# Four-layer graph network forward pass, sparse path with dense fallback

A Trainium2 kernel in Tile, and a series of changes to it. Each change is traced through the code, then its result is given.

`sparse_layers` computes four graph layers over 2708 nodes of 512 features, in 22 blocks of up to 128 rows, and `dense_layers` runs under `tc.If(n_over > 0)` when a block needs more node tiles than `ROOM` gives it. In layer 3 the first `WHOLE3` blocks are summed by `whole_tile(j)`, which adds source block `j` to one PSUM tile per block in `whole`, while the blocks of `order3` use rows gathered by indirect DMA and the packed adjacency. The TensorEngine forms the sums, the Scalar and Vector engines split the operands and normalise, and Tile generates the semaphores between them. `finish3` collects up to two blocks in `moments`, normalises them together and stores their rows of `out`. Inside the `order3` loop `due` gathers `ROOM[b]` per block and each `whole_tile` call spends `FETCHES3` of it.

## The inputs

The reference program's inputs, by name, type and shape:

~~~text
x: float32 [2708, 512]
adj: float32 [2708, 2708]
L0_gnn_W: float32 [512, 512]
L0_gnn_b: float32 [512]
L2_gnn_W_sa: float32 [512, 512]
L2_gnn_a_sa: float32 [1, 1024]
L2_gnn_W_gcnb: float32 [512, 512]
L2_gnn_b_gcnb: float32 [512]
L2_gnn_Wa: float32 [1, 1024]
L2_gnn_ba: float32 [1]
L2_gnn_Wb: float32 [1, 1024]
L2_gnn_bb: float32 [1]
L3_gnn_weight: float32 [512, 512]
~~~

## The kernel

This version passes the check below. Parts that the changes do not touch are left out, as marked.

~~~python
from contextlib import ExitStack, contextmanager
import concourse.bass as bass
import concourse.tile as tile
from concourse import mybir
from concourse.masks import make_identity
from concourse._compat import with_exitstack
F32 = mybir.dt.float32
F32R = mybir.dt.float32r
BF16 = mybir.dt.bfloat16
F16 = mybir.dt.float16
I32 = mybir.dt.int32
AF = mybir.ActivationFunctionType
ALU = mybir.AluOpType
AX = mybir.AxisListType
PSUM = bass.MemoryType.PSUM
DRAM = bass.MemoryType.DRAM
P = 128
LN_EPS = 1e-5
HEAD_EPS = 1e-12
SUM_EPS = 1e-5
SLOPE = 0.01
MASKED = 1e30
WHOLE128 = 1.5 * 2.0**30
ROOM = (0, 9, 8, 7, 7, 6, 6, 6, 5, 5, 5, 5, 5, 4, 4, 4, 4, 4, 4, 4, 4, 1)
DIRECT = {1: (0, 1), 2: (0,), 3: (0,), 5: (0,), 8: (0,), 9: (0,),
          13: (0,), 14: (0,), 15: (0,), 16: (0,), 17: (0,)}
GROUPS = (
    (1,), (2, 3), (4, 5, 6), (7, 8, 9), (10, 11, 12), (13, 14, 15), (16, 17, 18), (19, 20), (21,),
)
WHOLE3 = 5
AHEAD3 = 5
FETCHES3 = 3
def over_partitions(row: bass.AP, n: int):
    return bass.AP(tensor=row.tensor, offset=row.offset, ap=[[0, P], [1, n]])
@with_exitstack
def dense_layers(
    ctx: ExitStack,
    tc: tile.TileContext,
    x: bass.AP,
    adj: bass.AP,
    adj_t: bass.AP,
    w0_t: bass.AP,
    b0: bass.AP,
    w_sa: bass.AP,
    a_sa: bass.AP,
    w_gcnb: bass.AP,
    b_gcnb: bass.AP,
    wa: bass.AP,
    ba: bass.AP,
    wb: bass.AP,
    bb: bass.AP,
    w3_t: bass.AP,
    out: bass.AP,
):
    nc = tc.nc
    N, D = x.shape
    KC = D // P
    NB = -(-N // P)
    W = 2 * P
    NG = -(-N // W)
    CH = 3
    NFULL = N // P
    AHEAD = 6
    PREP = 2
    def rows(b: int) -> int:
        return min(P, N - b * P)
    def width(g: int) -> int:
        return min(W, N - g * W)
    def blocks(g: int):
        return [b for b in (2 * g, 2 * g + 1) if b < NB]
# ... lines 71 to 73 left out
    NPART = len(parts)
    PER_LAYER = NG * NPART
    const = ctx.enter_context(tc.tile_pool(name="const", bufs=1))
    feat = ctx.enter_context(tc.tile_pool(name="feat", bufs=1))
    fa_ctx = ctx.enter_context(ExitStack())
    stream = ctx.enter_context(tc.tile_pool(name="stream", bufs=AHEAD + 1))
    work = ctx.enter_context(tc.tile_pool(name="work", bufs=2))
    small = ctx.enter_context(tc.tile_pool(name="small", bufs=4))
    ps_mm = ctx.enter_context(tc.tile_pool(name="ps_mm", bufs=6, space=PSUM))
    ps_sm = ctx.enter_context(tc.tile_pool(name="ps_sm", bufs=2, space=PSUM))
    fb = [feat.tile([P, D], F32, tag=f"fb{b}", name=f"fb{b}") for b in range(NB)]
    fc = [feat.tile([P, D], F32, tag=f"fc{b}", name=f"fc{b}") for b in range(NB)]
    fa_pool = fa_ctx.enter_context(tc.tile_pool(name="feat_a", bufs=1))
    fa = [fa_pool.tile([P, D], F32, tag=f"fa{b}", name=f"fa{b}") for b in range(NB)]
    ident = const.tile([P, P], F32, name="ident")
    make_identity(nc, ident)
    ident_b = const.tile([P, P], BF16, name="ident_b")
    nc.vector.tensor_copy(ident_b, ident)
    ones = const.tile([P, 1], F32, name="ones")
    nc.vector.memset(ones, 1.0)
    half = const.tile([P, NB], F32, name="half")
    nc.vector.memset(half, 0.5)
    neg_half = const.tile([P, 1], F32, name="neg_half")
    nc.vector.memset(neg_half, -0.5)
    b0_row = const.tile([P, D], F32, name="b0_row")
    nc.scalar.dma_start(b0_row, over_partitions(b0, D))
    bg_row = const.tile([P, D], F32, name="bg_row")
    nc.scalar.dma_start(bg_row, over_partitions(b_gcnb, D))
    ba_col = const.tile([P, 1], F32, name="ba_col")
    nc.scalar.dma_start(ba_col, over_partitions(ba, 1))
    bb_col = const.tile([P, 1], F32, name="bb_col")
    nc.scalar.dma_start(bb_col, over_partitions(bb, 1))
    row_sum = const.tile([P, NB], F32, name="row_sum")
    row_cnt = const.tile([P, NB], F32, name="row_cnt")
    dinv = const.tile([P, NB], F32, name="dinv")
    head = const.tile([P, NB], F32, name="head")
    rdeg = const.tile([P, NB], F32, name="rdeg")
    nc.vector.memset(row_sum, 1.0)
    nc.vector.memset(row_cnt, 1.0)
    cols = const.tile([P, NB, 6], F32, name="cols")
# ... lines 114 to 116 left out
    def load_until(k: int):
        while issued[0] <= min(k, 4 * PER_LAYER - 1):
# ... lines 119 to 122 left out
            t = stream.tile([P, CH, W], F32, tag="adj", name=f"adj{i}")
# ... lines 124 to 131 left out
    def run_layer(layer: int, products, prep, finish):
# ... lines 133 to 135 left out
        for k in range(PER_LAYER):
            for q in range(k, min(k + PREP, PER_LAYER - 1) + 1):
                if q not in ready:
                    load_until(base + q + (AHEAD - PREP))
                    ready[q] = prep(*divmod(q, NPART), chunk_of.pop(base + q))
            g, part = divmod(k, NPART)
            operands = ready.pop(k)
            if part == 0:
                acc = {
                    b: [ps_mm.tile([P, D], F32, tag="mm", name=f"l{layer}_{n}_{b}") for n in products]
# ... lines 146 to 164 left out
    def transposed(pool, src, b: int, dt, eye, name: str):
        m = rows(b)
        ps = ps_sm.tile([P, KC, P], dt, tag="sm", name=f"{name}p{b}")
        for k in range(KC):
            nc.tensor.transpose(ps[:, k, :m], src[:m, k * P : (k + 1) * P], eye[:m, :m])
        t = pool.tile([P, KC, P], dt, tag=name, name=f"{name}{b}", bufs=2)
        nc.scalar.copy(t[:, :, :m], ps[:, :, :m])
        return t
    def project(xt, b: int, weight, name: str):
        m = rows(b)
        ps = ps_mm.tile([P, D], F32, tag="mm", name=f"{name}{b}")
        for k in range(KC):
            nc.tensor.matmul(
                ps[:m, :], xt[:, k, :m], weight[:, k, :], start=(k == 0), stop=(k == KC - 1)
            )
        return ps
    def as_row(dst, src, name: str):
        for b0_ in range(0, NB, KC):
            ps = ps_sm.tile([P, KC * P], F32, tag="sm", name=f"{name}{b0_}")
# ... lines 184 to 191 left out
    def layernorm(dst, t, m: int, name: str):
        st = small.tile([P, 6], F32, tag="st", name=f"st_{name}")
        nc.vector.bn_stats(st[:m], t[:m])
        mv = small.tile([P, 2], F32, tag="mv", name=f"mv_{name}")
        nc.vector.bn_aggr(mv[:m], st[:m])
        rs = small.tile([P, 1], F32, tag="rs", name=f"rs_{name}")
# ... lines 198 to 202 left out
    def weights(dst, src):
        nc.scalar.dma_start(dst, src.rearrange("(k p) o -> p k o", p=P))
    with tc.tile_pool(name="pre0", bufs=1) as pre:
        w0 = pre.tile([P, KC, D], F32, name="w0")
        weights(w0, w0_t)
        for b in range(NB):
            m = rows(b)
            nc.scalar.dma_start(fb[b][:m], x[b * P : b * P + m, :])
            ar = pre.tile([P, N], F32, tag="arow", name=f"arow{b}", bufs=2)
# ... lines 212 to 230 left out
    def finish0(b, ps):
        m = rows(b)
        t = work.tile([P, D], F32, tag="t", name=f"t0_{b}")
        nc.vector.tensor_tensor(t[:m], ps[:m], fc[b][:m], op=ALU.add)
        nc.vector.scalar_tensor_tensor(
            t[:m], t[:m], dinv[:m, b : b + 1], fb[b][:m], op0=ALU.mult, op1=ALU.add
        )
        layernorm(fa[b], t, m, f"0_{b}")
    run_layer(0, ["y"], lambda g, part, a: [[(a, fc)]], finish0)
    with tc.tile_pool(name="l1", bufs=1) as l1:
        head_row = l1.tile([P, N], F32, name="head_row")
        as_row(head_row, lambda b: head[:, b : b + 1], "head_")
        def prep1(g, part, a):
            j0, nj, r = parts[part]
            w = width(g)
            inc = l1.tile([P, CH, W], F32, tag="inc", name=f"inc{g}_{part}", bufs=PREP + 2)
# ... lines 247 to 253 left out
        def finish1(b, ps):
            m = rows(b)
            t = work.tile([P, D], F32, tag="t", name=f"t1_{b}")
            nc.vector.scalar_tensor_tensor(
                t[:m], ps[:m], rdeg[:m, b : b + 1], fa[b][:m], op0=ALU.mult, op1=ALU.add
            )
            layernorm(fb[b], t, m, f"1_{b}")
        run_layer(1, ["e"], prep1, finish1)
    with tc.tile_pool(name="l2", bufs=1) as l2:
        sl_row = l2.tile([P, N], F32, name="sl_row")
        with tc.tile_pool(name="pre2", bufs=1) as pre:
            wsa = pre.tile([P, KC, D], F32, name="wsa")
            weights(wsa, w_sa)
            wg = pre.tile([P, KC, D], F32, name="wg")
            weights(wg, w_gcnb)
            a_rows = pre.tile([P, 2 * D], F32, name="a_rows")
            nc.scalar.dma_start(a_rows, over_partitions(a_sa, 2 * D))
            vrows = pre.tile([4 * KC, P], F32, name="vrows")
            nc.scalar.dma_start(vrows[: 2 * KC], wa.rearrange("o (c q) -> (o c) q", q=P))
            nc.scalar.dma_start(vrows[2 * KC :], wb.rearrange("o (c q) -> (o c) q", q=P))
            vec = pre.tile([P, 6, KC], F32, name="vec")
            pv = ps_sm.tile([P, KC * P], F32, tag="sm", name="pv")
            nc.tensor.transpose(pv[:, : 4 * KC], vrows, ident[: 4 * KC, : 4 * KC])
            nc.vector.tensor_copy(vec[:, 0:4, :].rearrange("p t k -> p (t k)"), pv[:, : 4 * KC])
            for s in range(2):
                for k in range(KC):
                    scr = work.tile([P, D], F32, tag="t", name=f"scr{s}_{k}")
# ... lines 281 to 284 left out
            for b in range(NB):
# ... lines 286 to 289 left out
                pc = ps_sm.tile([P, KC * P], F32, tag="sm", name=f"pc{b}")
# ... lines 291 to 300 left out
        with tc.tile_pool(name="main2", bufs=2) as main:
            sums = {}
            def prep2(g, part, a):
# ... lines 304 to 306 left out
                if part == 0:
                    sums[g] = [
                        main.tile([P, W], F32, tag=f"sum_{n}", name=f"sum_{n}{g}") for n in "eab"
                    ]
                se, sa, sb = sums[g]
                z = main.tile([P, CH, W], F32, tag="z", name=f"z{g}_{part}", bufs=2)
# ... lines 313 to 319 left out
                e = main.tile([P, CH, W], F32, tag="e", name=f"e{g}_{part}", bufs=PREP + 2)
# ... lines 321 to 339 left out
            def finish2(b, p_b, p_a):
                m = rows(b)
                g, ib = divmod(b, 2)
                pc = ps_sm.tile([P, KC * P], F32, tag="sm", name=f"ps2_{b}")
# ... lines 344 to 347 left out
                att = small.tile([P, 4], F32, tag="att", name=f"att{b}")
# ... lines 349 to 355 left out
                t = work.tile([P, D], F32, tag="t", name=f"t2_{b}")
# ... lines 357 to 368 left out
    l3 = ctx.enter_context(tc.tile_pool(name="l3", bufs=1))
    xw = [l3.tile([P, D], F32R, tag=f"xw{b}", name=f"xw{b}") for b in range(NB)]
    with tc.tile_pool(name="pre3", bufs=1) as pre:
        bw = pre.tile([P, KC, D], BF16, name="bw")
        for k in range(KC):
            w3 = pre.tile([P, D], F32, tag="w3", name=f"w3_{k}")
            nc.scalar.dma_start(w3, w3_t[k * P : (k + 1) * P, :])
            neg = pre.tile([P, D], F32, tag="neg", name=f"neg{k}")
# ... lines 377 to 380 left out
        for b in range(NB):
            m = rows(b)
            bx = pre.tile([P, D], BF16, tag="bx", name=f"bx{b}", bufs=2)
# ... lines 384 to 387 left out
    def prep3(g, part, a):
# ... lines 389 to 391 left out
        hi = l3.tile([P, CH, W], F32R, tag="hi", name=f"hi{g}_{part}", bufs=PREP + 2)
        lo = l3.tile([P, CH, W], F32R, tag="lo", name=f"lo{g}_{part}", bufs=PREP + 2)
# ... lines 394 to 398 left out
    def finish3(b, ps):
        m = rows(b)
        t = work.tile([P, D], F32, tag="t", name=f"t3_{b}")
        nc.vector.scalar_tensor_tensor(
            t[:m], ps[:m], 0.0, fb[b][:m], op0=ALU.max, op1=ALU.add
        )
        o = work.tile([P, D], F32, tag="o", name=f"o{b}")
        layernorm(o, t, m, f"3_{b}")
        nc.scalar.dma_start(out[b * P : b * P + m, :], o[:m])
    run_layer(3, ["o"], prep3, finish3)
@with_exitstack
def sparse_layers(ctx, tc, x, adj, adj_t, w0_t, b0, w_sa, a_sa, w_gcnb, b_gcnb, wa, ba, wb, bb, w3_t,
                  out, over):
    nc = tc.nc
    N, D = x.shape
    KC = D // P
    NB = -(-N // P)
    PAD = N
    FW = D + 4
    def rows(b: int) -> int:
        return min(P, N - b * P)
    def direct(b: int):
        return tuple(range(NB)) if b == 0 else DIRECT.get(b, ())
    def tiles(b: int) -> int:
        return len(direct(b)) + ROOM[b]
    const = ctx.enter_context(tc.tile_pool(name="s_const", bufs=1))
    feat = ctx.enter_context(tc.tile_pool(name="s_feat", bufs=1))
    small = ctx.enter_context(tc.tile_pool(name="s_small", bufs=4))
    dram = ctx.enter_context(tc.tile_pool(name="s_dram", bufs=1, space=DRAM))
    f = [feat.tile([P, FW], F32, tag=f"f{b}", name=f"f{b}") for b in range(NB)]
    f0_other = feat.tile([P, FW], F32, tag="f0_other", name="f0_other")
    first = [f[0], f0_other]
    packed = [feat.tile([P, NB, P], F32, tag="a0", name="a0")] + [
        feat.tile([P, tiles(b), rows(b)], F32, tag=f"a{b}", name=f"a{b}") for b in range(1, NB)
    ]
    index_of = {
        g[0]: const.tile([P, sum(ROOM[b] for b in g)], I32, tag=f"i{g[0]}", name=f"i{g[0]}")
# ... lines 436 to 441 left out
    y_rows = dram.tile([PAD + P, D], F32, tag="y_rows", name="y_rows")
    x1_rows = dram.tile([PAD + P, D], F32, tag="x1_rows", name="x1_rows")
    x2_rows = dram.tile([PAD + P, FW], F32, tag="x2_rows", name="x2_rows")
    xw_rows = dram.tile([PAD + P, D], F16, tag="xw_rows", name="xw_rows")
    ident = const.tile([P, P], F32, name="s_ident")
    make_identity(nc, ident)
    ones = const.tile([P, 1], F32, name="s_ones")
    nc.vector.memset(ones, 1.0)
    ones_b = const.tile([P, 1], BF16, name="s_ones_b")
    nc.vector.memset(ones_b, 1.0)
    neg_half = const.tile([P, 1], F32, name="s_neg_half")
    nc.vector.memset(neg_half, -0.5)
    row_sum = const.tile([P, NB], F32, name="s_row_sum")
    nc.vector.memset(row_sum, 1.0)
    dinv = const.tile([P, NB], F32, name="s_dinv")
    rdeg = const.tile([P, NB], F32, name="s_rdeg")
    found = const.tile([P, NB], F32, name="s_found")
    nc.vector.memset(found, 0.0)
    dia = const.tile([P, NB], F32, name="s_dia")
    dia_own = const.tile([P, NB], F32, name="s_dia_own")
    nc.vector.memset(dia_own, 0.0)
    dia_pos = const.tile([P, NB], F32, name="s_dia_pos")
    own0 = const.tile([P, NB], F32, name="s_own0")
    own1 = const.tile([P, NB], F32, name="s_own1")
    head0_row = const.tile([P, P], F32, name="s_head0_row")
    vl_row = const.tile([P, D], F32, name="s_vl_row")
    for t in (*f, f0_other):
        nc.vector.memset(t[:, D + 1 :], 0.0)
    def own_by_itself(b: int) -> bool:
        return b not in direct(b)
    def gathered(pool, dst_w: int, src, b: int, i: int, dtype=F32):
        t = pool.tile([P, FW if dst_w > D else D], dtype, tag="xg", name=f"xg{b}_{i}")
        nc.gpsimd.indirect_dma_start(
            out=t[:, :dst_w], out_offset=None, in_=src[:, :],
            in_offset=bass.IndirectOffsetOnAxis(ap=index[b][:, i : i + 1], axis=0),
        )
        return t
    @contextmanager
    def in_order():
# ... lines 481 to 485 left out
        for i in traced[start:]:
            if i.engine in ahead:
                tc.add_manual_dep(
# ... lines 489 to 495 left out
    def rsqrt_of(dst, v, m: int, n: int, name: str):
        r = small.tile([P, 2, 4], F32, tag="rsqs", name=f"rsqs_{name}")
        r0, r1 = r[:m, 0, :n], r[:m, 1, :n]
        nc.scalar.activation(r0, v, AF.Sqrt)
        newton(dst, v, r0, r1, n)
# ... lines 501 to 509 left out
    def layernorm(dst, t, m: int, name: str, on_pool: bool = False, on_act: bool = False):
        st = small.tile([P, 6], F32, tag="st", name=f"st_{name}")
        nc.vector.bn_stats(st[:m], t[:m])
        mv = small.tile([P, 2], F32, tag="mv", name=f"mv_{name}")
        nc.vector.bn_aggr(mv[:m], st[:m])
        rs = small.tile([P, 2], F32, tag="rs", name=f"rs_{name}")
# ... lines 516 to 531 left out
    ps_mm = l01_ps.enter_context(tc.tile_pool(name="s_ps_mm", bufs=2, reuse_waits="tile", space=PSUM))
    l0_ps = ctx.enter_context(ExitStack())
    ps_t = l0_ps.enter_context(
        tc.tile_pool(name="s_ps_t", bufs=1, side="right", reuse_waits="tile", space=PSUM)
    )
    ps_s = l0_ps.enter_context(
        tc.tile_pool(name="s_ps_s", bufs=1, side="right", reuse_waits="tile", space=PSUM)
    )
    l01 = ctx.enter_context(ExitStack())
    heads = l01.enter_context(tc.tile_pool(name="s_heads", bufs=1, reuse_waits="tile"))
    head_row = heads.tile([P, N], F32, name="s_head_row")
    with tc.tile_pool(name="s_pre", bufs=1) as pre:
        TM = max(ROOM)
        TS = max(sum(ROOM[b] for b in g) for g in GROUPS)
        GM = max(len(g) for g in GROUPS)
        NT = NB + 3
        CUT = (NB // 2) * P
        arows = {}
        row_sums = pre.tile([P, NB, 2], F32, name="s_row_sums")
        def place_of_x(b: int):
            return f[b] if b else first[1]
        def load(b: int):
            m = rows(b)
            arows[b] = []
            for c0, c1 in ((0, CUT), (CUT, N)):
                ar = pre.tile([P, CUT], F32, tag="arow", name=f"arow{b}_{c0}", bufs=4)
                nc.sync.dma_start(ar[:m, : c1 - c0], adj[b * P : b * P + m, c0:c1])
                arows[b].append(ar[:m, : c1 - c0])
        def load_x(b: int):
            m = rows(b)
            nc.sync.dma_start(place_of_x(b)[:m, :D], x[b * P : b * P + m, :])
            nc.sync.dma_start(packed[0][:m, b, :], adj_t[b * P : b * P + m, 0:P])
# ... lines 564 to 567 left out
        w0 = pre.tile([P, KC, D], F32, name="s_w0")
        nc.scalar.dma_start(w0, w0_t.rearrange("(k p) o -> p k o", p=P))
        zero = pre.tile([P, D], F32, tag="y", name="s_zero", bufs=3)[:, :P]
# ... lines 571 to 577 left out
        masked = pre.tile([P, FW - D], F32, name="s_masked")
# ... lines 579 to 582 left out
        tri = pre.tile([P, P], F32, name="s_tri")
# ... lines 584 to 588 left out
        step = pre.tile([P, P], BF16, name="s_step")
# ... lines 590 to 593 left out
        off_dia = pre.tile([P, P], BF16, name="s_off_dia")
        nc.vector.tensor_scalar(off_dia, ident, 0.0, None, op0=ALU.is_equal)
        slot = pre.tile([P, TM * P], mybir.dt.int16, name="s_slot")
        nc.gpsimd.iota(slot, pattern=[[1, TM * P]], base=0, channel_multiplier=0)
        turn_i = pre.tile([P, TM], I32, name="s_turn_i")
        nc.gpsimd.iota(turn_i, pattern=[[P, TM]], base=1, channel_multiplier=1)
        order = pre.tile([P, TM], F32, name="s_order")
        nc.vector.tensor_copy(order, turn_i)
        start_i = pre.tile([P, NB], I32, name="s_start_i")
        nc.gpsimd.iota(start_i, pattern=[[P, NB]], base=-PAD, channel_multiplier=0)
        start = pre.tile([P, NB], F32, name="s_start")
        nc.vector.tensor_copy(start, start_i)
        lane_i = pre.tile([P, GM], I32, name="s_lane_i")
        nc.gpsimd.iota(lane_i, pattern=[[0, GM]], base=0, channel_multiplier=1)
        lane = pre.tile([P, GM], BF16, name="s_lane")
        nc.vector.tensor_copy(lane, lane_i)
        keep = pre.tile([P, GM, NB], BF16, name="s_keep")
        nc.vector.memset(keep, 1.0)
        nc.vector.memset(keep[:, :, 0:1], 0.0)
        def sum_rows(b: int):
            m = rows(b)
            for h, ar in enumerate(arows[b]):
                unused = pre.tile([P, CUT], mybir.dt.uint8, tag="unused", name=f"unused{b}_{h}", bufs=1)
                nc.scalar.activation(
                    unused[:m, : ar.shape[1]], ar, AF.Copy, accum_out=row_sums[:m, b, h : h + 1]
                )
        def degree(b: int):
            m = rows(b)
            deg = small.tile([P, 1], F32, tag="deg", name=f"deg{b}")
            nc.vector.scalar_tensor_tensor(
                deg[:m], row_sums[:m, b, 0:1], 1.0, row_sums[:m, b, 1:2], op0=ALU.add, op1=ALU.add
            )
            degree_of[b] = deg
        degree_of = {}
        def root(b: int):
            m = rows(b)
            deg = degree_of[b]
            root_ = small.tile([P, 2], F32, tag="root", name=f"root{b}")
            nc.scalar.activation(root_[:m, 0:1], deg[:m], AF.Sqrt)
            degree_of[b] = (deg, root_)
        def inverse_root(b: int):
            m = rows(b)
            deg, root_ = degree_of.pop(b)
            newton(dinv[:m, b : b + 1], deg[:m], root_[:m, 0:1], root_[:m, 1:2], 1)
        search = {}
        group_of = {b: g for g in GROUPS for b in g}
        def mark(b: int):
# ... lines 641 to 643 left out
            if i == 0:
                find = ps_s.tile([P, D], F32, tag="find", name=f"find{b}", bufs=2)
# ... lines 646 to 651 left out
            mask = pre.tile([P, NB * P], BF16, tag="mask", name=f"mask{b}", bufs=2)
            nc.vector.memset(mask[:, N:], 0.0)
            for ar, c0 in zip(arows[b], (0, CUT)):
# ... lines 655 to 658 left out
                if own_by_itself(b) and 0 <= own < ar.shape[1]:
# ... lines 660 to 663 left out
                    scr = small.tile([P, P], F32, tag="dia", name=f"dia{b}", bufs=1)
# ... lines 665 to 675 left out
        def own_diagonal(b: int):
            if own_by_itself(b):
                g, m = group_of[b], rows(b)
                nc.vector.scalar_tensor_tensor(
                    dia_own[:m, b : b + 1], search[g]["hits"][:m, g.index(b), b : b + 1], 0.0,
                    dia[:m, b : b + 1], op0=ALU.is_equal, op1=ALU.mult,
                )
        def count(g):
            b0_, G = g[0], len(g)
            hit = small.tile([P, GM, NB], BF16, tag="hit", name=f"hit{b0_}")
            nc.vector.tensor_scalar(hit[:, :G], search[g]["hits"], 0.0, None, op0=ALU.is_gt)
            turn = small.tile([P, GM, NB], F32, tag="turn", name=f"turn{b0_}")
# ... lines 688 to 693 left out
            table = small.tile([P, GM, NT], BF16, tag="table", name=f"table{b0_}")
# ... lines 695 to 697 left out
        def count_partitions(g):
            b0_, G = g[0], len(g)
            nc.tensor.matmul(
                search[g]["before"], tri, found[:, b0_ : b0_ + G], start=True, stop=True
            )
        def steps_of(g):
            b0_, G = g[0], len(g)
            table, diff = search[g]["table"], search[g]["diff"]
            base = small.tile([P, 2, GM], F32, tag="base", name=f"base{b0_}")
# ... lines 707 to 718 left out
        def look_up(g):
            b0_, G = g[0], len(g)
            base, diff = search[g]["base"], search[g]["diff"]
            steps = small.tile([P, GM, NT], BF16, tag="steps", name=f"steps{b0_}")
            nc.scalar.copy(steps[:, :G], diff.rearrange("p (g c) -> p g c", g=G))
            looked = ps_s.tile([P, D], F32, tag="looked", name=f"looked{b0_}", bufs=1)
            T = sum(ROOM[b] for b in g)
            lv = looked[:, : T * NT].rearrange("p (t c) -> p t c", t=T)
            after = pre.tile([P, TS * P], BF16, tag="after", name=f"after{b0_}", bufs=1)
# ... lines 728 to 740 left out
        def keep_looked(g):
            T = sum(ROOM[b] for b in g)
            look = pre.tile([P, TS, NT], F32, tag="look", name=f"look{g[0]}", bufs=2)
            nc.scalar.copy(look[:, :T], search[g]["looked"])
            search[g]["look"] = look
        def list_nodes(g):
            b0_ = g[0]
            T = sum(ROOM[b] for b in g)
            look = search.pop(g)["look"]
            own = small.tile([P, TS], F32, tag="turns", name=f"turns{b0_}")
            at = 0
# ... lines 752 to 770 left out
            row_at = small.tile([P, TS], I32, tag="row_at", name=f"row_at{b0_}")
# ... lines 772 to 785 left out
        def fetch(n: int):
            for b, t, row in to_fetch[:n]:
                nc.gpsimd.indirect_dma_start(
                    out=packed[b][:, t + len(direct(b)), :], out_offset=None, in_=adj_t,
                    in_offset=bass.IndirectOffsetOnAxis(ap=row, axis=0), element_offset=b * P,
                )
            del to_fetch[:n]
        sum0 = ps_mm.tile([P, D], F32, tag="sum0", name="l0_0", bufs=1)
        summed = []
        x_t, y_of = {}, {}
        def transpose_x(b: int):
            m = rows(b)
            xr = place_of_x(b)
            pt = ps_t.tile([P, KC, P], F32, tag="t", name=f"pt0_{b}")
            for k in range(KC):
                nc.tensor.transpose(pt[:, k, :m], xr[:m, k * P : (k + 1) * P], ident[:m, :m])
            x_t[b] = pt
        def keep_transposed(b: int):
            m = rows(b)
            pt = x_t[b]
            xt = pre.tile([P, KC, P], F32, tag="xt", name=f"xt0_{b}", bufs=2)
            nc.scalar.copy(xt[:, :, :m], pt[:, :, :m])
            x_t[b] = xt
        def project0(b: int):
            m = rows(b)
            xt = x_t.pop(b)
            ps = ps_mm.tile([P, D], F32, tag="mm", name=f"y{b}")
            for k in range(KC):
# ... lines 814 to 817 left out
        def scale0(b: int):
            m = rows(b)
            ps = y_of[b]
            y = f[0] if b == 0 else pre.tile([P, D], F32, tag="y", name=f"yt{b}", bufs=3)
            nc.scalar.activation(y[:m, :D], ps[:m], AF.Copy, scale=dinv[:m, b : b + 1])
            nc.scalar.dma_start(y_rows[b * P : b * P + m, :], y[:m, :D])
            y_of[b] = y
# ... lines 825 to 835 left out
        def grow0(b: int):
            y, m = y_of.pop(b), rows(b)
            nc.tensor.matmul(
                sum0, packed[0][:m, b, :], y[:m, :D], start=(not summed),
                stop=(len(summed) == NB - 1),
            )
            summed.append(b)
        def add_row_sums(g):
            b0_, n, m = g[0], len(g), rows(g[0])
            nc.vector.tensor_tensor(
                row_sum[:m, b0_ : b0_ + n], row_sums[:m, b0_ : b0_ + n, 0],
                row_sums[:m, b0_ : b0_ + n, 1], op=ALU.add,
            )
        counts_of = {}
        def count_positive(g, pool):
            b0_, G, m = g[0], len(g), rows(g[0])
            hr = ps_s.tile([P, D], F32, tag="find", name=f"hr{b0_}", bufs=2)
# ... lines 853 to 858 left out
            for k, b in enumerate(g):
                n, nd = tiles(b), len(direct(b))
                valid = small.tile([P, TM], BF16, tag="valid", name=f"valid{b}")
                nc.vector.tensor_scalar(valid[:, : ROOM[b]], index[b], PAD, None, op0=ALU.is_lt)
                pos = pool.tile([P, max(ROOM) + 2, P], BF16, tag="pos", name=f"pos{b}", bufs=1)
# ... lines 864 to 870 left out
        def head_steps(g):
            b0_, G, m = g[0], len(g), rows(g[0])
            at = slice(b0_, b0_ + G)
            hd = small.tile([P, 3, GM], F32, tag="hd", name=f"hd{b0_}")
            h0, h1, cv = (hd[:m, c, :G] for c in range(3))
            r = small.tile([P, 2, GM], F32, tag="root", name=f"root_h{b0_}")
# ... lines 877 to 886 left out
            def roots():
                nc.scalar.activation(r0, h1, AF.Sqrt)
            def shares():
# ... lines 890 to 893 left out
                if g == (0,):
                    counts_of[g] = ps_s.tile([P, D], F32, tag="find", name="hr0", bufs=2)
# ... lines 896 to 900 left out
            def spread():
                hr = counts_of[g]
                for k in range(G):
                    nc.tensor.transpose(
                        hr[:, k * m : (k + 1) * m], hd[:m, 0, k : k + 1].to_broadcast([m, P]),
                        ident[:m, :m],
                    )
            def keep_heads():
                hr = counts_of.pop(g)
                dst = head0_row if g == (0,) else head_row[:, b0_ * P : b0_ * P + G * m]
                nc.scalar.copy(dst, hr[:, : G * m])
            return [counts, roots, shares, spread, keep_heads]
        counts0 = small.tile([P, 2], F32, tag="counts", name="counts0", bufs=1)
        def count_block0():
            for h, ar in enumerate(arows.pop(0)):
                nc.vector.tensor_scalar(
                    ar, ar, 0.0, 0.0, op0=ALU.is_gt, op1=ALU.add, accum_out=counts0[:, h : h + 1]
                )
        last_at = {g: arrival.index(g[-1]) for g in GROUPS}
        NTURN = len(arrival)
        def came(at: int):
            return arrival[at] if 0 <= at < NTURN else None
        def each(action, at: int):
            if 0 <= at < NTURN:
                action(arrival[at])
        def turn(at: int):
            step_of = {at - last_at[g]: g for g in GROUPS}
            def chain(action, since: int):
                if since in step_of:
                    action(step_of[since])
# ... lines 931 to 957 left out
        room = pre.tile([1, NB], F32, name="s_room")
        for b in range(NB):
            nc.vector.memset(room[:, b : b + 1], float(P * ROOM[b]))
        tot = ps_s.tile([P, D], F32, tag="find", name="tot", bufs=2)
        nc.tensor.matmul(tot[0:1, :NB], ones, found, start=True, stop=True)
        n_over = pre.tile([1, 1], F32, name="s_n_over")
# ... lines 964 to 966 left out
    work = ctx.enter_context(tc.tile_pool(name="s_work", bufs=2, side="right", reuse_waits="tile"))
    w2 = ctx.enter_context(ExitStack())
    wp = w2.enter_context(tc.tile_pool(name="s_w2", bufs=1, side="right", reuse_waits="tile"))
    wsa = wp.tile([P, KC, D], F32, name="s_wsa")
    bw = wp.tile([P, KC, D], BF16, name="s_bw")
    vr_row = wp.tile([P, D], F32, name="s_vr_row")
    sequence = [0, 1, NB - 1, *range(2, NB - 1)]
    def features(b: int, i: int, old0):
        j = direct(b)[i]
        return f[j] if j else old0
    sum1 = ps_mm.tile([P, D], F32, tag="sum1", name="l1_0", bufs=1)
    with tc.tile_pool(name="s_l0", bufs=10, reuse_waits="tile") as lp:
        a_row = lp.tile([P, 2, D], F32, tag="a_row", name="s_a_row", bufs=1)
        vec = lp.tile([P, 2, KC], F32, tag="vec", name="s_vec", bufs=1)
        def attention_loads():
            nc.scalar.dma_start(wsa, w_sa.rearrange("(k p) o -> p k o", p=P))
            for s in range(2):
                nc.scalar.dma_start(
                    a_row[:, s, :], over_partitions(a_sa[0, s * D : (s + 1) * D], D)
                )
        def attention_columns(s: int):
            for k in range(KC):
                scr = lp.tile([P, D], F32, tag="scr", name=f"scr{s}_{k}", bufs=1)
                nc.vector.scalar_tensor_tensor(
                    scr, wsa[:, k, :], 1.0, a_row[:, s, :], op0=ALU.mult, op1=ALU.mult,
                    accum_out=vec[:, s, k : k + 1],
                )
        def attention_rows():
            for s, row in enumerate((vl_row, vr_row)):
                pv = ps_t.tile([P, KC, P], F32, tag="t", name=f"pv{s}")
# ... lines 997 to 1001 left out
        def signs(k: int):
            w3 = work.tile([P, D], F32, tag="xb", name=f"s_w3_{k}")
            nc.scalar.dma_start(w3, w3_t[k * P : (k + 1) * P, :])
            neg = lp.tile([P, D], F32, tag="scr", name=f"s_neg{k}", bufs=1)
# ... lines 1006 to 1011 left out
        def grow1(j: int):
            r = rows(j)
            inc = lp.tile([P, P], F32, tag="inc0", name=f"inc0_{j}", bufs=2)
# ... lines 1015 to 1030 left out
        def several(*actions):
            def act():
                for a in actions:
                    a()
            return act
# ... lines 1036 to 1045 left out
        for at, b in enumerate(sequence):
            m = rows(b)
            if b:
# ... lines 1049 to 1052 left out
                for i, j in enumerate(direct(b)):
                    if j == b:
                        own = lp.tile([P, D], F32, tag="own", name=f"y_own{b}", bufs=1)
# ... lines 1056 to 1060 left out
                ps = ps_mm.tile([P, D], F32, tag="mm", name=f"l0_{b}")
# ... lines 1062 to 1070 left out
            t = work.tile([P, D], F32, tag="t", name=f"t0_{b}")
# ... lines 1072 to 1082 left out
    wp2 = w2.enter_context(tc.tile_pool(name="s_w22", bufs=1, side="right", reuse_waits="tile"))
    vrows = wp2.tile([2 * KC, P], F32, name="s_vrows")
    nc.scalar.dma_start(vrows[:KC], wa[0, :D].rearrange("(c q) -> c q", q=P))
    nc.scalar.dma_start(vrows[KC:], wb[0, :D].rearrange("(c q) -> c q", q=P))
    bab = wp2.tile([P, 2], F32, name="s_bab")
    nc.scalar.dma_start(bab[:, 0:1], over_partitions(ba, 1))
    nc.scalar.dma_start(bab[:, 1:2], over_partitions(bb, 1))
    own_row = wp2.tile([P, 2, D], F32, name="s_own_row")
    nc.scalar.dma_start(own_row[:, 0, :], over_partitions(wa[0, D:], D))
    nc.scalar.dma_start(own_row[:, 1, :], over_partitions(wb[0, D:], D))
    bg_row = wp2.tile([P, D], F32, name="s_bg_row")
    nc.scalar.dma_start(bg_row, over_partitions(b_gcnb, D))
    wg = wp2.tile([P, KC, D], F32, name="s_wg")
    nc.scalar.dma_start(wg, w_gcnb.rearrange("(k p) o -> p k o", p=P))
    wab = wp2.tile([P, 2, KC], F32, name="s_wab")
    l2_ps = ctx.enter_context(ExitStack())
    ps_acc = l2_ps.enter_context(
        tc.tile_pool(name="s_ps_acc", bufs=2, side="right", reuse_waits="tile", space=PSUM)
    )
    state = {}
    def old_new(b: int):
        return (f[b], f[b]) if b else (first[0], first[1])
    def open_block(b: int, pool, ps_pool, tag: str):
        m = rows(b)
        old, _ = old_new(b)
        own = small.tile([P, 5], F32, tag="own", name=f"own{b}")
        for c, row in enumerate((vl_row, own_row[:, 0, :], own_row[:, 1, :])):
            scr = work.tile([P, D], F32, tag="xb", name=f"scr2_{b}_{c}")
# ... lines 1111 to 1115 left out
        slp = ps_pool.tile([P, KC * P], F32, tag=tag, name=f"slp{b}")
        nc.tensor.transpose(slp[:, :m], own[:m, 0:1].to_broadcast([m, P]), ident[:m, :m])
        sl = pool.tile([P, P], F32, tag="sl", name=f"sl{b}")
        nc.vector.tensor_copy(sl[:, :m], slp[:, :m])
        esum = pool.tile([P, P], F32, tag="esum", name=f"esum{b}")
        state[b] = {"own": own, "sl": sl, "esum": esum, "src": {}, "ae": {}, "parts": []}
    def weights_of(ev, av, sl, a, scores, name: str):
        n = len(scores)
        for i, score in enumerate(scores):
            nc.scalar.activation(ev[:, i, :], sl, AF.Identity, bias=score)
        nc.vector.scalar_tensor_tensor(ev, ev, SLOPE, ev, op0=ALU.mult, op1=ALU.max)
        nc.vector.tensor_scalar(av, a, 0.0, MASKED, op0=ALU.is_equal, op1=ALU.mult)
        nc.vector.tensor_tensor(ev, ev, av, op=ALU.add)
        nc.scalar.activation(ev, ev, AF.Exp, scale=-1.0)
# ... lines 1130 to 1138 left out
    def finish1(b: int, ps):
        m = rows(b)
        old, new = (f[b], f[b]) if b else (first[1], first[0])
        t = work.tile([P, D], F32, tag="t", name=f"t1_{b}")
# ... lines 1143 to 1152 left out
    with tc.tile_pool(name="s_l1", bufs=8, reuse_waits="tile") as lp:
        pv = ps_mm.tile([P, D], F32, tag="mm", name="pv2")
        nc.tensor.transpose(pv[:, : 2 * KC], vrows, ident[: 2 * KC, : 2 * KC])
        nc.vector.tensor_copy(wab.rearrange("p t k -> p (t k)"), pv[:, : 2 * KC])
        def grow2(j: int, n: int):
            r = rows(j)
            st = state[0]
            ae = lp.tile([P, 2, P], F32, tag="ae0", name=f"ae0_{j}", bufs=2)
# ... lines 1161 to 1172 left out
        for at, b in enumerate(sequence):
            m = rows(b)
            if b:
# ... lines 1176 to 1178 left out
                ps = ps_mm.tile([P, D], F32, tag="mm", name=f"l1_{b}")
                for i0 in range(0, len(src), 4):
                    n = min(4, len(src) - i0)
                    a = packed[b][:, i0 : i0 + n, :]
                    inc = lp.tile([P, 4, P], F32, tag="inc", name=f"inc{b}_{i0}", bufs=3)
# ... lines 1184 to 1197 left out
            if at == 1:
                open_block(0, wp2, ps_mm, "mm")
                state[0]["acc"] = ps_acc.tile([P, KC, 2 * P], F32, tag="acc", name="acc0")
# ... lines 1201 to 1204 left out
    xw0 = feat.tile([P, D], F32R, tag="xw0", name="xw0")
    with tc.tile_pool(name="s_l2o", bufs=1, reuse_waits="tile") as op, \
            tc.tile_pool(name="s_l2", bufs=2, reuse_waits="tile") as lp, \
            tc.tile_pool(name="s_ps_pr", bufs=2, reuse_waits="tile", space=PSUM) as ps_pr, \
            tc.tile_pool(name="s_ps_s2", bufs=2, reuse_waits="tile", space=PSUM) as ps_s2:
        ident_b = op.tile([P, P], BF16, name="s_ident_b")
        nc.vector.tensor_copy(ident_b, ident)
        CH = 3
        def parts_of_sums(b: int):
            runs = [(i, min(CH, tiles(b) - i)) for i in range(0, tiles(b), CH)]
            return ([None] if own_by_itself(b) else []) + runs
        def prepare(b: int, c: int):
# ... lines 1217 to 1220 left out
            if run is None:
                own = st["own"]
                ae = lp.tile([P, 2, P], F32, tag="aeo", name=f"aeo{b}", bufs=2)
# ... lines 1224 to 1249 left out
            ae = lp.tile([P, CH, 2, P], F32, tag="ae", name=f"ae{b}_{i0}", bufs=3)
# ... lines 1251 to 1263 left out
            else:
                part = lp.tile([P, P], F32, tag="part", name=f"part{b}_{i0}")
# ... lines 1266 to 1270 left out
        def gathered_2(b: int, t: int):
            g = lp.tile([P, FW], F32, tag="xg", name=f"xg2_{b}_{t}", bufs=7)
            nc.gpsimd.indirect_dma_start(
                out=g, out_offset=None, in_=x2_rows[:, :],
                in_offset=bass.IndirectOffsetOnAxis(ap=index[b][:, t : t + 1], axis=0),
            )
            return g
        def accumulate(b: int, c: int):
            m = rows(b)
            st = state[b]
            if c == 0:
                st["acc"] = ps_acc.tile([P, KC, 2 * P], F32, tag="acc", name=f"acc{b}")
            ae, run = st["ae"].pop(c), st["parts"][c]
            last = c == len(st["parts"]) - 1
            if run is None:
# ... lines 1286 to 1292 left out
        def project2(b: int):
# ... lines 1294 to 1296 left out
            pt = op.tile([P, KC, 2, P], F32, tag="pt", name=f"pt2_{b}", bufs=1)
# ... lines 1298 to 1302 left out
            pc = ps_s2.tile([P, KC * P], F32, tag="sm", name=f"pc{b}")
# ... lines 1304 to 1308 left out
            ph = ps_pr.tile([P, D], F32, tag="pr", name=f"ph{b}")
            pg = ps_pr.tile([P, D], F32, tag="pr", name=f"pg{b}")
# ... lines 1311 to 1316 left out
        def finish2(b: int):
# ... lines 1318 to 1321 left out
            att = small.tile([P, 4], F32, tag="att", name=f"att{b}")
# ... lines 1323 to 1330 left out
            t = work.tile([P, D], F32, tag="t", name=f"t2_{b}")
# ... lines 1332 to 1343 left out
            bx = op.tile([P, D], BF16, tag="bx", name=f"bx{b}", bufs=2)
            nc.vector.tensor_scalar(bx[:m], new[:m, :D], 0.0, None, op0=ALU.is_gt)
            st["bx"] = bx
        def sign_product(b: int):
            m = rows(b)
            bx = state.pop(b)["bx"]
            tb = ps_s2.tile([P, KC, P], BF16, tag="sm", name=f"tb{b}")
            for k in range(KC):
                nc.tensor.transpose(tb[:, k, :m], bx[:m, k * P : (k + 1) * P], ident_b[:m, :m])
            xt = op.tile([P, KC, P], BF16, tag="xt3", name=f"xt3_{b}", bufs=2)
            nc.scalar.copy(xt[:, :, :m], tb[:, :, :m])
            px = ps_pr.tile([P, D], F32, tag="pr", name=f"px{b}")
# ... lines 1356 to 1361 left out
            xw = op.tile([P, D], F16, tag="xw", name=f"xw{b}", bufs=2)
# ... lines 1363 to 1365 left out
        def open_and_list(b: int):
            open_block(b, lp, ps_s2, "sm")
            state[b]["parts"] = parts_of_sums(b)
# ... lines 1369 to 1396 left out
    with tc.tile_pool(name="s_l3", bufs=11, reuse_waits="tile") as lp, \
            tc.tile_pool(name="s_ps_w", bufs=1, reuse_waits="tile", space=PSUM) as ps_w, \
            tc.tile_pool(name="s_ps_3", bufs=3, reuse_waits="tile", space=PSUM) as ps_3:
        W3 = WHOLE3 * P
        CH3 = 4
        PW = max(CH3 * P, W3)
        def halves_of(a, r: int, w: int, name: str):
            p = lp.tile([P, 2, PW], F32R, tag="parts", name=f"p{name}", bufs=4)
            low, high = p[:r, 0, :w], p[:r, 1, :w]
            nc.scalar.copy(high, a)
            nc.vector.tensor_tensor(low, a, high.bitcast(F32), op=ALU.subtract)
            return p
        turn = [0]
        def widened(t, r: int, name: str):
            g = lp.tile([P, D], F32R, tag="wide", name=f"w{name}", bufs=4)
# ... lines 1412 to 1418 left out
        def finish3(b: int, ps, more: bool):
            m = rows(b)
            old = f[b] if b else first[1]
            k = len(moments)
            t = work.tile([P, D], F32, tag=("t", "xb")[k], name=f"t3_{b}")
            nc.vector.scalar_tensor_tensor(
                t[:m], ps[:m], 0.0, old[:m, :D], op0=ALU.max, op1=ALU.add
            )
            st = small.tile([P, 6], F32, tag="st", name=f"st_3_{b}")
            nc.vector.bn_stats(st[:m], t[:m])
            mv = moments[0][2] if k else small.tile([P, 2, 2], F32, tag="mv3", name=f"mv_3_{b}")
            nc.vector.bn_aggr(mv[:m, k, :], st[:m])
            moments.append((b, t, mv))
            if more:
                return
            n = len(moments)
            rs = small.tile([P, 2, 2], F32, tag="rs3", name=f"rs_3_{b}")
            mean, v = mv[:m, :n, 0], mv[:m, :n, 1]
            nc.vector.tensor_scalar(v, v, LN_EPS, None, op0=ALU.add)
            rsqrt_of(rs[:m, 0, :n], v, m, n, f"3_{b}")
            nc.vector.scalar_tensor_tensor(
                rs[:m, 1, :n], mean, -1.0, rs[:m, 0, :n], op0=ALU.mult, op1=ALU.mult
            )
            for k, (b, t, _) in enumerate(moments):
                nc.scalar.activation(
                    t[:m], t[:m], AF.Identity, bias=rs[:m, 1, k : k + 1],
                    scale=rs[:m, 0, k : k + 1],
                )
                nc.sync.dma_start(out[b * P : b * P + m, :], t[:m])
            moments.clear()
        sources3 = {}
        def gather3(b: int):
            sources3[b] = [gathered(lp, D, xw_rows, b, t, F32R) for t in range(ROOM[b])]
        order3 = [NB - 1, *range(WHOLE3, NB - 1)]
        gather3(order3[0])
        gather3(order3[1])
        whole = [ps_w.tile([P, D], F32, tag=f"w{b}", name=f"l3_{b}") for b in range(WHOLE3)]
        def whole_tile(j: int):
            r = rows(j)
            if j:
                g = lp.tile([P, D], F16, tag="xs", name=f"xs{j}", bufs=4)
                nc.sync.dma_start(g[:r], xw_rows[j * P : j * P + r, :])
                g = widened(g, r, f"s{j}")
            else:
                g = xw0
            a = lp.tile([P, W3], F32, tag="aw", name=f"aw{j}", bufs=4)
            nc.sync.dma_start(a[:r], adj_t[j * P : j * P + r, :W3])
            p = halves_of(a[:r], r, W3, f"w{j}")
            for b in range(WHOLE3):
                for h in range(2):
                    nc.tensor.matmul(
                        whole[b], p[:r, h, b * P : (b + 1) * P], g[:r, :],
                        start=(j == 0 and h == 0), stop=(j == NB - 1 and h == 1),
                    )
        j = 0
        while j < AHEAD3:
            whole_tile(j)
            j += 1
        due = 0
        for at, b in enumerate(order3):
            m = rows(b)
            xo = lp.tile([P, D], F16, tag="xo", name=f"xo{b}", bufs=3)
            nc.sync.dma_start(xo[:m], xw_rows[b * P : b * P + m, :])
            xo = widened(xo, m, f"o{b}")
            if at + 1 < len(order3) and at:
                gather3(order3[at + 1])
            src = [xw0] * len(direct(b)) + sources3.pop(b)
            ps = ps_3.tile([P, D], F32, tag="mm", name=f"l3_{b}")
            dp = lp.tile([P, 2, P], F32R, tag="dp", name=f"dp{b}", bufs=2)
            nc.scalar.activation(
                dp[:m, 1, :m], ident[:m, :m], AF.Copy, scale=dia_own[:m, b : b + 1]
            )
            nc.vector.scalar_tensor_tensor(
                dp[:m, 0, :m], ident[:m, :m], dia_own[:m, b : b + 1],
                dp[:m, 1, :m].bitcast(F32), op0=ALU.mult, op1=ALU.subtract,
            )
            for h in range(2):
                nc.tensor.matmul(
                    ps[:m], dp[:m, h, :m], xo[:m, :], start=(h == 0), stop=False
                )
            for i0 in range(0, tiles(b), CH3):
                n = min(CH3, tiles(b) - i0)
                p = halves_of(
                    packed[b][:, i0 : i0 + n, :].rearrange("p n i -> p (n i)"), P, n * m,
                    f"{b}_{i0}",
                )
                for i in range(n):
                    for h in range(2):
                        nc.tensor.matmul(
                            ps[:m], p[:, h, i * m : (i + 1) * m], src[i0 + i],
                            start=False, stop=(i0 + i == len(src) - 1 and h == 1),
                        )
            pending = bool(moments)
            finish3(b, ps, not pending and b not in (order3[0], order3[-1]))
            if j == NB and whole and len(moments) == 1:
                finish3(WHOLE3 - len(whole), whole.pop(0), False)
            due += ROOM[b]
            while j < NB and due >= FETCHES3:
                whole_tile(j)
                j += 1
                due -= FETCHES3
        while whole:
            finish3(WHOLE3 - len(whole), whole.pop(0), len(whole) % 2 == 1)
@with_exitstack
def kernel_body(
    ctx: ExitStack,
    tc: tile.TileContext,
    x: bass.AP,
    adj: bass.AP,
    adj_t: bass.AP,
    w0_t: bass.AP,
    b0: bass.AP,
    w_sa: bass.AP,
    a_sa: bass.AP,
    w_gcnb: bass.AP,
    b_gcnb: bass.AP,
    wa: bass.AP,
    ba: bass.AP,
    wb: bass.AP,
    bb: bass.AP,
    w3_t: bass.AP,
    out: bass.AP,
):
    nc = tc.nc
    args = (x, adj, adj_t, w0_t, b0, w_sa, a_sa, w_gcnb, b_gcnb, wa, ba, wb, bb, w3_t, out)
    flag = ctx.enter_context(tc.tile_pool(name="flag", bufs=1))
    over = flag.tile([1, 1], I32, name="over")
    sparse_layers(tc, *args, over)
    n_over = nc.values_load(over[0:1, 0:1], min_val=0, max_val=-(-x.shape[0] // P))
    with tc.If(n_over > 0):
        dense_layers(tc, *args)
def kernel(
    x, adj, L0_gnn_W, L0_gnn_b, L2_gnn_W_sa, L2_gnn_a_sa, L2_gnn_W_gcnb, L2_gnn_b_gcnb,
    L2_gnn_Wa, L2_gnn_ba, L2_gnn_Wb, L2_gnn_bb, L3_gnn_weight,
):
# ... lines 1554 to 1574 left out
    for name, a in given.items():
        a = np.ascontiguousarray(a)
        arrays[f"in_{name}_dram"] = a
        args.append(
            nc.dram_tensor(
# ... lines 1580 to 1582 left out
    args.append(nc.dram_tensor("out_dram", x.shape, F32, kind="ExternalOutput").ap())
# ... lines 1584 to 1588 left out
~~~

## The check

Each version is built for the chip and then run in the instruction-level simulator with its race detector on. The run must end, and the outputs must be finite and agree with the reference within bounds. A version can fail by a data race (a PSUM bank conflict among them), a semaphore race, a deadlock, NaN or inf, wrong values, a read of memory that it has not written, or a refusal by the build. The simulator fills memory that was never written with NaN and refuses most reads of bytes that still belong to an earlier tile. Tile gives a tile its slot at its first write; tiles of one tag take their slots in the order in which the code first writes them, while other ready work may be reordered; a deadlock over slots is found when the kernel is built.

## Change 1, to the kernel above

~~~diff
--- before.py
+++ after.py
@@ -28,7 +28,7 @@
     (1,), (2, 3), (4, 5, 6), (7, 8, 9), (10, 11, 12), (13, 14, 15), (16, 17, 18), (19, 20), (21,),
 )
 WHOLE3 = 5
-AHEAD3 = 5
+AHEAD3 = 3
 FETCHES3 = 3
 def over_partitions(row: bass.AP, n: int):
     return bass.AP(tensor=row.tensor, offset=row.offset, ap=[[0, P], [1, n]])
@@ -1517,8 +1517,6 @@
                 whole_tile(j)
                 j += 1
                 due -= FETCHES3
-        while whole:
-            finish3(WHOLE3 - len(whole), whole.pop(0), len(whole) % 2 == 1)
 @with_exitstack
 def kernel_body(
     ctx: ExitStack,
~~~

The change lowers `AHEAD3` from 5 to 3, so fewer `whole_tile` calls precede the `order3` loop, and deletes the closing `while whole` loop. Two things are to be checked: whether every tile in `whole` is popped and passed to `finish3` inside the `order3` loop, and whether `j` reaches `NB`, closing the accumulations in `whole`, before any of those tiles is read.

`order3` is block 21 followed by blocks 5 to 20. `j` enters the loop at 3, so 19 `whole_tile` calls remain, at 3 of `due` each: 57. The running sum of `ROOM[b]` is 56 after block 15 and 60 after block 16, so `j` is 22 only from block 17 on. Block 21 is flushed alone, and 5 to 16 fill `moments` in pairs, (5, 6) to (15, 16). Blocks 17, 18 and 19 each leave one entry, and each pops one tile: blocks 0, 1 and 2. Block 20 is `order3[-1]`, so `more` is False, `moments.clear()` runs and `len(moments) == 1` fails. Two tiles stay in `whole`.

The pop is guarded by `j == NB`, and `j` becomes 22 after `whole_tile(21)`, whose `h == 1` matmuls carry `stop`. Each popped tile therefore holds a closed sum.

Blocks 3 and 4 never enter `finish3`, which issues `nc.sync.dma_start(out[b * P : b * P + m, :], t[:m])`. Rows 384 to 639 of `out` stay unwritten and read as NaN.

Verdict: it produces NaN or inf.

Result: the version produced NaN or inf.

~~~text
output 0 (2708, 512): relative error nan (under 2e-2 is asked for); farthest at (384, 0): nan for -0.6187410354614258; 131072 of 1386496 elements are not finite
~~~

## Change 2, to the kernel above

~~~diff
--- before.py
+++ after.py
@@ -27,9 +27,9 @@
 GROUPS = (
     (1,), (2, 3), (4, 5, 6), (7, 8, 9), (10, 11, 12), (13, 14, 15), (16, 17, 18), (19, 20), (21,),
 )
-WHOLE3 = 5
+WHOLE3 = 4
 AHEAD3 = 5
-FETCHES3 = 3
+FETCHES3 = 4
 def over_partitions(row: bass.AP, n: int):
     return bass.AP(tensor=row.tensor, offset=row.offset, ap=[[0, P], [1, n]])
 @with_exitstack
@@ -1517,8 +1517,6 @@
                 whole_tile(j)
                 j += 1
                 due -= FETCHES3
-        while whole:
-            finish3(WHOLE3 - len(whole), whole.pop(0), len(whole) % 2 == 1)
 @with_exitstack
 def kernel_body(
     ctx: ExitStack,
~~~

The change sets `WHOLE3` to 4 and `FETCHES3` to 4, which moves block 4 into `order3`, and deletes the closing `while whole` loop. Two things are to be checked: whether the `xg` slots suffice for the gathers of block 4 and of the block after it, and whether all four tiles of `whole` reach `finish3` before the `order3` loop ends.

The `xg` tag has the pool's 11 slots. `gather3(order3[0])` takes `ROOM[21]`, 1, and `gather3(order3[1])` takes `ROOM[4]`, 7. In block 4's pass `gather3` asks 6 more for block 5; with block 21's slot back, that is 13 tiles on 11 slots. Two gathers wait for block 4's matmuls to release tiles, and those matmuls read `dp`, `xo`, `packed[4]` and block 4's own gathers, nothing of block 5. The wait ends.

`j` enters the loop at 5, so 17 `whole_tile` calls remain, at 4 of `due` each: 68. Over 21, 4, 5 and onward the sum of `ROOM[b]` is 67 after block 16 and 71 after block 17. Blocks 4 to 17 flush in pairs, ending with (16, 17). With `j` at 22, blocks 18 and 19 leave one entry each and pop blocks 0 and 1. Block 20 is `order3[-1]`; it clears `moments` itself, so the pop's test fails.

Blocks 2 and 3 remain in `whole` when the loop ends. Their rows, 256 to 511 of `out`, are never stored and read as NaN.

Verdict: it produces NaN or inf.

Result: the version produced NaN or inf.

~~~text
output 0 (2708, 512): relative error nan (under 2e-2 is asked for); farthest at (256, 0): nan for -0.6508201360702515; 131072 of 1386496 elements are not finite
~~~

## Change 3, to the kernel above

~~~diff
--- before.py
+++ after.py
@@ -1517,8 +1517,6 @@
                 whole_tile(j)
                 j += 1
                 due -= FETCHES3
-        while whole:
-            finish3(WHOLE3 - len(whole), whole.pop(0), len(whole) % 2 == 1)
 @with_exitstack
 def kernel_body(
     ctx: ExitStack,
~~~

The change deletes the `while whole` loop that follows the `order3` loop and leaves the constants as they are. Two things are to be checked: whether the call inside the `order3` loop, under `j == NB and whole and len(moments) == 1`, finishes all five tiles of `whole`, and whether `moments` is empty after the last block so that every row of `out` is stored.

`j` enters the `order3` loop at 5, and the 17 remaining `whole_tile` calls cost 3 of `due` each: 51. Over 21, 5, 6 and onward the sum of `ROOM[b]` is 48 after block 13 and 52 after block 14, so `j` is 22 when block 15 starts. Block 21 is flushed alone, and 5 to 14 go in the pairs (5, 6) to (13, 14), so `moments` is empty there. Blocks 15, 16, 17, 18 and 19 each call `finish3` with `more` True, leave one entry, and meet `j == NB and whole and len(moments) == 1`. Each pops one tile, blocks 0 to 4 in turn, and the `False` argument flushes the pair. Five tiles need five such blocks, and there are five.

After block 19's pair `moments` is empty. Block 20 is `order3[-1]`, so `more` is False: it is appended, normalised, stored and cleared alone. Blocks 0 to 4, 5 to 20 and 21 have each passed once through the store in `finish3`. The deleted loop would have found `whole` empty.

Verdict: it passes the check.

Result: the version passed the check.

## Change 4, on top of change 3

~~~diff
--- before.py
+++ after.py
@@ -27,9 +27,9 @@
 GROUPS = (
     (1,), (2, 3), (4, 5, 6), (7, 8, 9), (10, 11, 12), (13, 14, 15), (16, 17, 18), (19, 20), (21,),
 )
-WHOLE3 = 5
-AHEAD3 = 5
-FETCHES3 = 3
+WHOLE3 = 4
+AHEAD3 = 4
+FETCHES3 = 3.5
 def over_partitions(row: bass.AP, n: int):
     return bass.AP(tensor=row.tensor, offset=row.offset, ap=[[0, P], [1, n]])
 @with_exitstack
~~~

The change sets `WHOLE3` and `AHEAD3` to 4 and `FETCHES3` to 3.5, so block 4 joins `order3` and `due` becomes fractional. Two things are to be checked: whether `j` reaches `NB` early enough for the `order3` loop to finish all four tiles of `whole`, and whether block 4 gets its complete sum from `sources3`, `packed` and `dia_own`.

`j` enters the loop at 4, and the 18 remaining `whole_tile` calls cost 3.5 each: 63. Over 21, 4, 5 and onward `ROOM[b]` sums to 59 after block 14 and 63 after block 15. Halves are exact in floating point: after block 14 `j` is 20 and `due` is 3.0, block 15 makes it 7.0, and two calls bring `j` to 22. Blocks 4 to 15 flush in pairs, so `moments` is then empty. Blocks 16, 17, 18 and 19 each leave one entry and pop blocks 0, 1, 2 and 3. Block 20, as `order3[-1]`, flushes alone.

`DIRECT` has no key 4, so `direct(4)` is empty and `tiles(4)` is `ROOM[4]`, 7. `gather3(order3[1])` supplies seven sources, and the `i0` steps 0 and 4 pair them with `packed[4]` tiles 0 to 6, `stop` falling on index 6. The `dp` matmuls with `start=(h == 0)` add the diagonal that `own_diagonal` put in `dia_own`. Block 5's gathers may wait among the 11 `xg` slots, but block 4's matmuls read none of them, so its slots are released.

Verdict: it passes the check.

Result: the version passed the check.

## Change 5, on top of change 3

~~~diff
--- before.py
+++ after.py
@@ -28,8 +28,8 @@
     (1,), (2, 3), (4, 5, 6), (7, 8, 9), (10, 11, 12), (13, 14, 15), (16, 17, 18), (19, 20), (21,),
 )
 WHOLE3 = 5
-AHEAD3 = 5
-FETCHES3 = 3
+AHEAD3 = 3
+FETCHES3 = 3.5
 def over_partitions(row: bass.AP, n: int):
     return bass.AP(tensor=row.tensor, offset=row.offset, ap=[[0, P], [1, n]])
 @with_exitstack
~~~

The change lowers `AHEAD3` from 5 to 3 and raises `FETCHES3` from 3 to 3.5, so `whole_tile` calls are spread differently over the `order3` loop. Two things are to be checked: whether enough blocks that leave one entry in `moments` remain after `j` reaches `NB` to empty `whole`, and whether the last block's `finish3` leaves no entry of `moments` unstored.

`j` enters the loop at 3, so 19 `whole_tile` calls remain, at 3.5 of `due` each: 66.5. Over 21, 5, 6 and onward `ROOM[b]` sums to 64 after block 17 and 68 after block 18, so `j` is 21 after block 17 and 22 after block 18. Block 21 is flushed alone, and blocks 5 to 18 flush in pairs, the last being (17, 18). Block 19 leaves one entry with `j == NB`, and `whole.pop(0)` gives block 0. Only block 20 follows, and it is `order3[-1]`: its `more` is False, so `moments` is empty when `len(moments) == 1` is tested. One pop serves five tiles.

Block 20 itself is appended, normalised and stored before `moments.clear()`, and block 19 was stored with block 0. `moments` ends with no unstored entry.

The loss is in `whole`: the finished sums of blocks 1, 2, 3 and 4 remain there when the loop ends, and the version it starts from has no code after the loop to pop them. Rows 128 to 639 of `out` are never written, and they read as NaN.

Verdict: it produces NaN or inf.

Result: the version produced NaN or inf.

~~~text
output 0 (2708, 512): relative error nan (under 2e-2 is asked for); farthest at (128, 0): nan for -0.6184443235397339; 262144 of 1386496 elements are not finite
~~~
